# A change to a kernel

A Trainium2 kernel in Tile. Each change is traced through the code before it is run; then its result is given, and at the end why.

## The inputs

From the reference program:

~~~python
kernel_name = 'mk_gnn_resnorm_d1_gnn_r8_db2771'
_drawn_inputs = setup_inputs
def setup_inputs(seed: int=0):
    np.random.seed(seed)
    _w = jnp.asarray
    def _rec_inputs():
        import jax
        import jax.numpy as jnp
        _gk = jax.random.key(seed)
        x = -0.000202 + 1 * jax.random.normal(jax.random.fold_in(_gk, 1), (6250, 128), jnp.float32)
        _s = jax.random.randint(jax.random.fold_in(_gk, 2), (100000,), 0, 6250, jnp.int32)
        _d = jax.random.randint(jax.random.fold_in(_gk, 3), (100000,), 0, 6250, jnp.int32)
        _loop = jnp.arange(6250, dtype=jnp.int32)
        src = jnp.concatenate([_s, _d, _loop])
        dst = jnp.concatenate([_d, _s, _loop])
        _o = jnp.argsort(dst, stable=True)
        src = src[_o]
        dst = dst[_o]
        edge_attr_128 = -6.47781e-05 + 0.999943 * jax.random.normal(jax.random.fold_in(_gk, 11), (206250, 128), jnp.float32)
        return (x, src, dst, edge_attr_128)
    x, src, dst, edge_attr_128 = _rec_inputs()
    def _L0_gnn_setup():
        import jax, jax.numpy as jnp
        import numpy as np
        N_NODES = 6250
        N_EDGES = 200000
        DIM_H = 128
        N_HEADS = 8
        OUT_DIM = DIM_H // N_HEADS
        key = jax.random.key(seed)
        ks = jax.random.split(key, 7)
        scale = 1.0 / np.sqrt(DIM_H)
        return {'h': jax.random.normal(ks[0], (N_NODES, DIM_H), dtype=jnp.float32), 'edge_attr': jax.random.normal(ks[1], (N_EDGES, DIM_H), dtype=jnp.float32), 'WQ': jax.random.normal(ks[2], (DIM_H, DIM_H), dtype=jnp.float32) * scale, 'WK': jax.random.normal(ks[3], (DIM_H, DIM_H), dtype=jnp.float32) * scale, 'WV': jax.random.normal(ks[4], (DIM_H, DIM_H), dtype=jnp.float32) * scale, 'WE': jax.random.normal(ks[5], (DIM_H, DIM_H), dtype=jnp.float32) * scale, 'edge_index': jax.random.randint(ks[6], (2, N_EDGES), 0, N_NODES, dtype=jnp.int64)}
    _L0_gnn_all = _L0_gnn_setup()
    _L0_gnn_in = {k: v for k, v in _L0_gnn_all.items() if k in ('WQ', 'WK', 'WV', 'WE')}
    del _L0_gnn_all
    return {'x': x, 'src': src, 'dst': dst, 'edge_attr_128': edge_attr_128, 'L0_gnn_WQ': _L0_gnn_in['WQ'], 'L0_gnn_WK': _L0_gnn_in['WK'], 'L0_gnn_WV': _L0_gnn_in['WV'], 'L0_gnn_WE': _L0_gnn_in['WE']}
def setup_inputs(seed=0):
    import zlib
    import numpy as np
    out = dict(_drawn_inputs(seed))
    spreads = {}
    factors = {}
    for name, (base, spread) in spreads.items():
        noise = np.random.default_rng([zlib.crc32(name.encode()), seed]).standard_normal(out[name].shape)
        drawn = base * np.exp(spread * noise) if base else spread * noise
        out[name] = jnp.asarray(drawn.astype(out[name].dtype))
    for name, factor in factors.items():
        out[name] = (out[name] * factor).astype(out[name].dtype)
    return out
~~~

## The kernel

This version passes the check below.

~~~python
from contextlib import ExitStack
import concourse.bass as bass
import concourse.tile as tile
from concourse import mybir
from concourse.bass import ds
from concourse._compat import with_exitstack
F32 = mybir.dt.float32
I32 = mybir.dt.int32
BF16 = mybir.dt.bfloat16
U8 = mybir.dt.uint8
AF = mybir.ActivationFunctionType
ALU = mybir.AluOpType
AX = mybir.AxisListType
P = 128
N, E, D, H, DH = 6250, 206250, 128, 8, 16
NT = (E + P - 1) // P
EPAD = NT * P
B = 4
G = 4
HW = 64
HALF = 16
DRIFT = 24
LEFT, RIGHT = 1, 1
XC = LEFT + N + RIGHT
MW = D + H
CH = 8
GB = 13
XB = 12
LOCK = XB + 6
STEP = 3
GLEAD = 2
OHB = 3
TAIL = 8
NX = 7
LAST = NT - TAIL
QL = N // P
HEAD = 132
NG = (NT + G - 1) // G
AHEAD = 2
EB = 6
SLAG = 2
WT = 8
RC = 16
NJ = (NT + WT - 1) // WT
QW = 42
QP = 3
QROWS = QP * QW
QLOOK = 3
QREG = 16
COL0 = 26
COLP = (5, 2)
COLN = 16
COLV = 80
COLL = 8
RING = 4096
SUMS = 8
XT_AT = RING + P
NB = (N + P - 1) // P
def cut_batches():
    out, t = [], 0
    while t < NT:
        k = B
        if t >= NT - TAIL:
            k = 2 if NT - t > 3 else 1
        out.append(range(t, t + k))
        t += k
    return out
def column_tiles():
    batches = cut_batches()
    at = (COL0 + k * COLP[0] // COLP[1] for k in range(len(batches)))
    return [batches[b][-1] for b in at if b < len(batches) and batches[b][-1] < NT - TAIL - 4 * B]
def col_runs(v):
    n = len(column_tiles()) * (P - COLV, COLV)[v]
    return -(-n // (COLN * P))
def column_runs(srcT, v):
    import numpy as np
    cols = srcT.reshape(NT, P)[column_tiles()]
    cols = (cols[:, :P - COLV], cols[:, P - COLV:])[v].ravel()
    runs = np.zeros((col_runs(v) * P, COLN), cols.dtype)
    runs.ravel()[:len(cols)] = cols
    return np.ascontiguousarray(runs.reshape(col_runs(v), P, COLN).transpose(1, 0, 2).reshape(P, -1))
def pair_of(t):
    return (t // (2 * G), t // G % 2) if t < LAST else (NT, 1)
def pair_start(k):
    return (2 * k * G * N + NT // 2) // NT - DRIFT
def window_start(t):
    k, half = pair_of(t)
    return QL * P + HW if k == NT else pair_start(k) + HALF * half
def q_built(j):
    return min(NB, (j * N // NJ + 3 * P - 1) // P)
@with_exitstack
def edge_attention(ctx: ExitStack, tc: tile.TileContext, x, xT, srcT, srcA, srcV, dstT, dstB, dst0, bnd, loB, onB, eaT,
                   wq, wkv, we, out, kv, qtab, qs, relD, relO):
    nc = tc.nc
    cp = ctx.enter_context(tc.tile_pool(name="const", bufs=1))
    xz = cp.tile([P, XC, 2], F32, name="xz")
    xT_sb = xz[:, :, 0]
    C0 = min(NT, HEAD)
    src_sb = [cp.tile([P, C0], I32, name="src0"), cp.tile([P, max(1, NT - C0)], I32, name="src1")]
    nc.sync.dma_start(src_sb[0], srcT[:, :C0])
    wkv_sb = cp.tile([D, 2 * D], F32, name="wkv_sb")
    nc.scalar.dma_start(wkv_sb, wkv)
    wq_sb = cp.tile([D, D], F32, name="wq_sb")
    we_sb = cp.tile([D, D], F32, name="we_sb")
    nc.scalar.dma_start(we_sb, we)
    nc.scalar.dma_start(wq_sb, wq)
    steps5 = cp.tile([P, HW], BF16, name="steps5")
    nc.sync.dma_start(steps5, onB)
    ones = cp.tile([P, 1], F32, name="ones")
    nc.vector.memset(ones, 1.0)
    iota_f = cp.tile([P, P], F32, name="iota_f")
    shift = cp.tile([P, 3 * P], F32, name="shift")
    ident = cp.tile([P, P], F32, name="ident")
    onehots = [cp.tile([P, 2, B, P], F32, name=f"onehot{i}") for i in range(OHB)]
    cnt_i = cp.tile([1, 1], I32, name="cnt_i")
    batches = cut_batches()
    nbat = len(batches)
    col_batches = [t // B for t in column_tiles()]
    col_at = [cp.tile([P, col_runs(v), COLN], I32, name=f"col_at{v}") for v in range(2)]
    def src_col(t):
        return src_sb[0][:, t:t + 1] if t < C0 else src_sb[1][:, t - C0:t - C0 + 1]
    with ExitStack() as fast:
        ip = fast.enter_context(tc.tile_pool(name="init", bufs=1))
        ep = fast.enter_context(tc.tile_pool(name="edges", bufs=EB))
        cuts = [XC * i // NX for i in range(NX + 1)]
        for i, (a, b) in enumerate(zip(cuts, cuts[1:])):
            st = ep.tile([P, CH * P], F32, name="ea")
            nc.sync.dma_start(st[:, :b - a], xT[:, a:b])
            if i % 2:
                nc.vector.tensor_copy(xT_sb[:, a:b], st[:, :b - a])
            else:
                nc.scalar.copy(xT_sb[:, a:b], st[:, :b - a])
        lo_sb = ip.tile([P, 2, 2], I32, name="lo_sb")
        nc.scalar.dma_start(lo_sb, loB.rearrange("(g p) h -> p g h", p=P))
        io_i = ip.tile([P, 3 * P], I32, name="io_i")
        nc.gpsimd.iota(io_i, pattern=[[1, 3 * P]], base=-P, channel_multiplier=-1)
        io2 = ip.tile([P, P], I32, name="io2")
        nc.gpsimd.iota(io2, pattern=[[1, P]], base=0, channel_multiplier=0)
        nc.vector.tensor_scalar(shift[:HW], io_i[:HW], 0, None, op0=ALU.is_equal)
        nc.vector.tensor_scalar(shift[HW:], io_i[HW:], HALF - HW, None, op0=ALU.is_equal)
        nc.vector.tensor_scalar(ident, io_i[:, P:2 * P], 0, None, op0=ALU.is_equal)
        for h in range(2):
            for tl in onehots:
                nc.vector.memset(tl[:, h, :, HW - HW * h:P - HW * h], 0.0)
        nc.vector.tensor_copy(iota_f, io2)
        dB_sb = [ip.tile([P, WT * P], I32, name="dB_sb", bufs=1)]
        nc.scalar.dma_start(dB_sb[0][:min(P, NJ)], dstB[:min(P, NJ)])
        bnd_c = ip.tile([P, (NJ + P - 1) // P], I32, name="bnd_c")
        nc.scalar.dma_start(bnd_c, bnd[1:].rearrange("o (g p) -> p (o g)", p=P))
        starts = ip.tile([1, NJ], I32, name="starts")
        nc.scalar.dma_start(starts, dst0)
        bnd_r = ip.tile([1, NJ], I32, name="bnd_r")
        nc.scalar.dma_start(bnd_r, bnd[:1, :NJ])
        nc.vector.tensor_tensor(starts, starts, bnd_r, op=ALU.min)
        nc.vector.tensor_scalar(starts, starts, QP, None, op0=ALU.mult)
        third = ip.tile([P, 1], I32, name="third")
        nc.gpsimd.iota(third, pattern=[[0, 1]], base=0, channel_multiplier=21846)
        nc.vector.tensor_scalar(third, third, 16, None, op0=ALU.arith_shift_right)
        node = ip.tile([P, 1], F32, name="node")
        nc.vector.tensor_copy(node, third)
        cn = ip.tile([P, 16], F32, name="cn")
        nc.vector.memset(cn, 0.0)
        counts = []
        def count(rows, cl, vals, hi):
            nc.vector.tensor_scalar(cl, vals, 0.0, float(hi), op0=ALU.max, op1=ALU.min)
            nc.vector.tensor_tensor(cl, cl, vals, op=ALU.is_equal)
            nc.vector.tensor_reduce(cn[:rows, len(counts):len(counts) + 1], cl, axis=AX.X, op=ALU.add)
            counts.append(rows)
        counted = []
        def from_window(i):
            a, k = i * P, min(P, NJ - i * P)
            if i == len(dB_sb):
                dB_sb.append(ip.tile([P, WT * P], I32, name="dB_sb", bufs=1))
                nc.sync.dma_start(dB_sb[i][:k], dstB[a:a + k])
            d = dB_sb[i]
            w = ip.tile([P, 1], F32, name="wq0", bufs=2)
            nc.vector.tensor_tensor(w[:k], d[:k, :1], bnd_c[:k, i:i + 1], op=ALU.min)
            r = ip.tile([P, WT * P], BF16, name="relq", bufs=1)
            nc.vector.tensor_scalar(r[:k], d[:k], w[:k], None, op0=ALU.subtract)
            nc.sync.dma_start(relD[a:a + k], r[:k])
            cl = ep.tile([P, CH * P], F32, name="ea")
            u = ip.tile([P, 2, WT * P], BF16, name="relo", bufs=1)
            nc.vector.tensor_tensor(u[:k, 0].rearrange("p (h e) -> p h e", h=2),
                                    d[:k].rearrange("p (h e) -> p h e", h=2),
                                    lo_sb[:k, i, :, None].to_broadcast([k, 2, WT * P // 2]), op=ALU.subtract)
            nc.sync.dma_start(relO[0, a:a + k], u[:k, 0])
            nc.vector.tensor_tensor(cl[:k], u[:k, 0], u[:k, 0], op=ALU.mult)
            v = ip.tile([P, WT * P], BF16, name="relv", bufs=1)
            nc.scalar.copy(u[:k, 1], cl[:k])
            nc.sync.dma_start(relO[1, a:a + k], u[:k, 1])
            nc.vector.tensor_tensor(v[:k], cl[:k], u[:k, 1], op=ALU.subtract)
            nc.sync.dma_start(relO[2, a:a + k], v[:k])
            counted.append((k, u, r))
        def count_window():
            k, u, r = counted.pop(0)
            cl = ep.tile([P, CH * P], F32, name="ea")
            count(k, cl[:k], r[:k], QW - 1)
            count(k, cl[:k], u[:k, 0], HW - 1)
        def late_loads():
            if NT > C0:
                nc.sync.dma_start(src_sb[1], srcT[:, C0:])
        def count_inside():
            nc.vector.tensor_reduce(cn[:, :1], cn, axis=AX.X, op=ALU.add)
            pc = psT.tile([1, 1], F32, name="pc", tag="oT")
            nc.tensor.matmul(pc, cn[:, :1], ones, start=True, stop=True)
            nc.vector.tensor_copy(cnt_i, pc)
        gp = fast.enter_context(tc.tile_pool(name="gather", bufs=GB))
        wp = fast.enter_context(tc.tile_pool(name="work", bufs=3))
        sp = fast.enter_context(tc.tile_pool(name="sums", bufs=7))
        psE = fast.enter_context(tc.tile_pool(name="psE", bufs=1, space=bass.MemoryType.PSUM))
        psQ = fast.enter_context(tc.tile_pool(name="psQ", bufs=1, space=bass.MemoryType.PSUM))
        psT = fast.enter_context(tc.tile_pool(name="psT", bufs=2, space=bass.MemoryType.PSUM))
        psA = fast.enter_context(tc.tile_pool(name="psA", bufs=2, space=bass.MemoryType.PSUM))
        psO = fast.enter_context(tc.tile_pool(name="psO", bufs=1, space=bass.MemoryType.PSUM))
        rows5 = [cp.tile([P, WT * P], BF16, name=f"rows5{i}") for i in range(3)]
        for tl in rows5:
            nc.vector.memset(tl, 1.0)
        def pair_bank(i, name, shape):
            pool, tag = ((psE, "eps"), (psT, "oT"), (psQ, "qps"), (psT, "oT"))[i % 4]
            return pool.tile(shape, F32, name=name, tag=tag)
        KB = 4
        def table(b0):
            st = ep.tile([P, CH * P], F32, name="ea").rearrange("p (k f) -> p k f", k=KB)
            blocks = range(b0, min(NB, b0 + KB))
            for b in blocks:
                n = min(P, N - b * P)
                ps = pair_bank(b, "kvacc", [P, 2 * D])
                made = nc.tensor.matmul(ps[:n], xT_sb[:, LEFT + b * P:LEFT + b * P + n], wkv_sb,
                                        start=True, stop=True)
                if b % 2:
                    nc.vector.tensor_copy(st[:n, b - b0, :], ps[:n])
                else:
                    nc.scalar.copy(st[:n, b - b0, :], ps[:n])
            full = [b for b in blocks if (b + 1) * P <= N]
            if full:
                nc.sync.dma_start(
                    kv[b0 * P:(b0 + len(full)) * P].rearrange("(b p) f -> p b f", p=P),
                    st[:, :len(full), :])
            if len(full) < len(blocks):
                b = blocks[-1]
                nc.sync.dma_start(kv[b * P:N], st[:N - b * P, b - b0, :])
            return made
        manual = []
        xbs, stores, norms, pending, ready, finished, loaded_x = {}, [], [], [], [], [], set()
        built, qwork, loaded, regs, rels = [], [], {}, [], {}
        def q_rows(q):
            n = min(P, N - q * P)
            ps = psT.tile([P, D], F32, name="qrows", tag="oT")
            nc.tensor.matmul(ps[:n], xT_sb[:, LEFT + q * P:LEFT + q * P + n], wq_sb, start=True, stop=True)
            yield ps
            st = wp.tile([P, QP, D], BF16, name="qst", bufs=2)
            r1 = wp.tile([P, D], F32, name="qr1", bufs=2)
            yield nc.vector.tensor_copy(st[:n, 0, :], ps[:n])
            yield nc.vector.tensor_tensor(r1[:n], ps[:n], st[:n, 0, :], op=ALU.subtract)
            yield nc.vector.tensor_copy(st[:n, 1, :], r1[:n])
            yield nc.vector.tensor_tensor(st[:n, 2, :], r1[:n], st[:n, 1, :], op=ALU.subtract)
            nc.sync.dma_start(qs[q * P * QP:(q * P + n) * QP].rearrange("(p s) f -> p s f", s=QP), st[:n])
            built.append(q)
        def build_q(until, now):
            while qwork or (now and len(built) < until):
                if not qwork:
                    qwork.append(q_rows(len(built)))
                if next(qwork[0], None) is None:
                    qwork.pop()
                if not now:
                    break
        def load_q(j):
            if j >= NJ or j in loaded:
                return
            if j % QREG == 0:
                regs[:] = nc.values_load_multi_w_load_instructions(
                    starts[0:1, j:min(NJ, j + QREG)], engines=(mybir.EngineType.SP,),
                    min_val=0, max_val=(N - QW) * QP,
                    skip_runtime_bounds_check_because="starts are bounded by bnd")[1]
            loaded[j] = wp.tile([QROWS, D], BF16, name="qw", bufs=QLOOK + 2)
            nc.sync.dma_start(loaded[j], qs[ds(regs[j % QREG], QROWS), :])
        def load_rel(c):
            if c in rels or c * RC >= NT:
                return
            n = min(RC, NT - c * RC) * P
            rels[c] = wp.tile([QROWS, RC * P], BF16, name="relb", bufs=2)
            nc.sync.dma_start(rels[c][:, :n], relD.rearrange("j e -> (j e)")[None, c * RC * P:c * RC * P + n]
                              .to_broadcast([QROWS, n]))
        chunks, aggs, sums, st8, expanded = {}, {}, {}, {}, {}
        ohs, ohTs = {}, {}
        def load_chunk(c):
            if c in chunks or c * CH >= NT:
                return
            n = min(CH, NT - c * CH) * P
            tl = ep.tile([P, CH * P], F32, name="ea")
            nc.sync.dma_start(tl[:, :n], eaT[:, c * CH * P:c * CH * P + n])
            chunks[c] = tl
        def ea_tiles(t, n):
            load_chunk(t // CH)
            j = t % CH * P
            return chunks[t // CH][:, j:j + n * P]
        def lag(b):
            return max(STEP, 12 - (b - LOCK) // 16)
        col_tiles, xz_bytes = {}, xz.rearrange("p n z -> p (n z)").bitcast(U8)
        used = [0]
        copied, projected = [0, 0], []
        share = [P - COLV, COLV]
        ahead, read, at_hand = [[], []], [0, 0], [None, None]
        def addresses(v):
            while len(ahead[v]) < 2 and read[v] < len(col_batches) * share[v]:
                r = read[v] // COLN
                read[v] += COLN
                ahead[v].append(nc.values_load_multi_w_load_instructions(
                    col_at[v][r % P:r % P + 1, r // P],
                    engines=((mybir.EngineType.Activation, mybir.EngineType.DVE)[v],),
                    min_val=XT_AT + 8 * LEFT - 4, max_val=XT_AT + 8 * (LEFT + N - 1),
                    skip_runtime_bounds_check_because="edges name nodes")[1])
        def column(at, n, dt):
            at = at.with_bounds(min_val=XT_AT + 8 * LEFT - 4, max_val=XT_AT + 8 * (LEFT + N - 1),
                                guaranteed_mod_val=0, out_of_modulus=4)
            return xz_bytes[:, ds(at - XT_AT, n)].bitcast(dt)
        def due(b, v, part):
            n = int((b + part - 1 - COL0 + COLL) * COLP[1] * share[v] / COLP[0] + 1e-6) // (1 + v) * (1 + v)
            return min(n, len(col_batches) * share[v])
        def copy(v):
            c, (k, i) = copied[v] % COLN, divmod(copied[v], share[v])
            if c == 0:
                addresses(v)
                at_hand[v] = ahead[v].pop(0)
            copied[v] += 1 + v
            if k not in col_tiles:
                col_tiles[k] = wp.tile([P, P], F32, name="xcol", bufs=6)
            to, at = col_tiles[k], at_hand[v]
            if v:
                i += share[0]
                nc.vector.tensor_tensor(to.bitcast(I32)[:, i:i + 2], column(at[c], 8, I32),
                                        column(at[c + 1], 8, I32), op=ALU.bitwise_or)
            else:
                nc.scalar.copy(to[:, i:i + 1], column(at[c], 4, F32))
        def columns(b, part=1.0):
            while copied[0] < due(b, 0, part):
                copy(0)
        def run(b, part):
            if due(b, 1, part) - copied[1] >= COLN // 2:
                for i in range(COLN // 2):
                    if i == COLN // 4:
                        yield
                    if copied[1] < len(col_batches) * share[1]:
                        copy(1)
        def project_columns(b):
            if b not in col_batches:
                return
            g = gathered[b]
            k = col_batches.index(b)
            pk = psT.tile([P, 2 * D], F32, name="colkv", tag="oT")
            nc.tensor.matmul(pk, col_tiles.pop(k), wkv_sb, start=True, stop=True)
            projected.append((g, pk))
        def place_columns():
            while projected:
                g, pk = projected.pop()
                nc.scalar.copy(g[:, B - 1, :], pk)
        def gather(b, made=None):
            rows, f = (x, D) if b < XB else (kv, 2 * D)
            g = gp.tile([P, B, 2 * D], F32, name="kvrows")
            for i, t in enumerate(batches[b]):
                if b in col_batches and i == B - 1:
                    continue
                k = min(P, (E - t * P + 63) // 64 * 64)
                if k < P:
                    nc.vector.memset(g[k:, i, :], 0.0)
                ins = nc.gpsimd.indirect_dma_start(
                    out=g[:k, i, :f], out_offset=None, in_=rows,
                    in_offset=bass.IndirectOffsetOnAxis(ap=src_col(t)[:k], axis=0))
                if i == 0 and b >= LOCK:
                    made = expanded[b - lag(b)]
                if i == 0 and made is not None:
                    tc.add_manual_dep(ins.ins, made.ins.name,
                                      mybir.DependencyInfo(mybir.DependencyClass.Sync, mybir.DependencyReason.DATA),
                                      reason="gathers keep to TensorE's pace")
            return g
        def project(g, n):
            pt = psT.tile([P, B, P], F32, name="xtps", tag="oT")
            for i in range(n):
                nc.tensor.transpose(pt[:, i, :], g[:, i, :D], ident)
            xgT = wp.tile([P, B, P], F32, name="xgT", tag="kq", bufs=2)
            nc.scalar.copy(xgT[:, :n], pt[:, :n])
            for i in range(0, n, 2):
                k = min(2, n - i)
                pk = pair_bank(i // 2, "kvps", [P, 2, 2 * D])
                for j in range(k):
                    nc.tensor.matmul(pk[:, j, :], xgT[:, i + j, :], wkv_sb, start=True, stop=True)
                nc.scalar.copy(g[:, i:i + k, :], pk[:, :k, :])
        def pairs(b):
            return 2 if b % 2 == 0 and b + 1 < nbat and batches[b + 1][-1] < LAST else 1
        def load_rows(c):
            if c < NJ and c not in rows_in:
                rows_in.add(c)
                nc.sync.dma_start(rows5[c % 3][:3], relO[:, c])
        marks, rows_in = {}, set()
        def stage_0(b):
            if b in ohs:
                return
            t0, n, k = batches[b][0], len(batches[b]), pairs(b)
            m = psO.tile([P, 2 * B, HW], F32, name="marks")
            for i in range(n if k == 1 else 2 * B):
                e0 = (t0 + i) % WT * P
                nc.tensor.matmul(m[:, i, :], rows5[(t0 + i) // WT % 3][:, e0:e0 + P], steps5, start=True, stop=True)
            oh = onehots[used[0] % OHB]
            used[0] += 1
            h = pair_of(t0)[1]
            for i in range(k):
                ohs[b + i] = oh[:, h + i]
            marks[b] = m, oh, h, n, k
        def mark(b):
            if b not in marks:
                return
            m, oh, h, n, k = marks.pop(b)
            base = oh[:, h, :n, HW * h:HW * h + HW]
            if k == 2:
                (p_, *dims) = [list(x) for x in base.ap]
                base = bass.AP(tensor=base.tensor, offset=base.offset, ap=[p_, [B * P + HW, 2], *dims])
                m = m.rearrange("p (k b) w -> p k b w", k=2)
            else:
                m = m[:, :n]
            nc.scalar.activation(base, m, AF.Relu)
        def stage_0t(b):
            if b in ohTs:
                return
            t0, n, k = batches[b][0], len(batches[b]), pairs(b)
            ohT = wp.tile([QROWS, 2 * B * P], BF16, name="onehotT", bufs=3)
            e0 = t0 % RC * P
            w = n * P if k == 1 else 2 * B * P
            nc.vector.tensor_scalar(ohT[:, :w], rels[t0 // RC][:, e0:e0 + w], node[:QROWS], None,
                                    op0=ALU.is_equal)
            for i in range(k):
                ohTs[b + i] = ohT[:, i * B * P:i * B * P + n * P]
        def stage_a(b, g):
            t0, n = batches[b][0], len(batches[b])
            if b < XB:
                project(g, n)
            ohT = ohTs.pop(b)
            pq = psQ.tile([P, B, D], F32, name="qps")
            for i in range(n):
                expanded[b] = nc.tensor.matmul(pq[:, i, :], ohT[:, i * P:i * P + P], loaded[t0 // WT],
                                               start=True, stop=True)
            pe = psE.tile([P, B, D], F32, name="eps")
            ea = ea_tiles(t0, n)
            for i in range(n):
                nc.tensor.matmul(pe[:, i, :], ea[:, i * P:i * P + P], we_sb, start=True, stop=True)
            st8[b] = [n, g, pq, pe]
        def products(b):
            n, g, pq, pe = st8[b]
            t0 = wp.tile([P, B, D], F32, name="kq", bufs=2)
            nc.vector.tensor_tensor(t0[:, :n], g[:, :n, :D], pq[:, :n], op=ALU.mult)
            yield
            nc.vector.tensor_tensor(t0[:, :n], t0[:, :n], pe[:, :n], op=ALU.mult)
            st8[b] = [n, g, t0]
        def scores(b):
            n, g, t0 = st8[b]
            sc = wp.tile([P, B, H], F32, name="sc")
            nc.vector.tensor_reduce(sc[:, :n], t0[:, :n].rearrange("p b (h d) -> p b h d", h=H),
                                    axis=AX.X, op=ALU.add)
            yield
            nc.vector.tensor_scalar(sc[:, :n], sc[:, :n], -20.0, 20.0, op0=ALU.max, op1=ALU.min)
            st8[b] = [n, g, sc]
        def weigh(b):
            n, g, sc = st8[b]
            m = wp.tile([P, B, MW], F32, name="msg")
            nc.scalar.activation(m[:, :n, D:], sc[:, :n], AF.Exp, scale=0.25)
            st8[b] = [n, g, m]
        def windows(q):
            return [(k, pair_start(k) - q * P) for k in range(min(NT, LAST + 2 * G - 1) // (2 * G))
                    if -HW - HALF < pair_start(k) - q * P < P]
        def add_windows(ps, q, first, stop):
            parts = windows(q)
            for i, (k, s) in enumerate(parts):
                nc.tensor.matmul(ps, shift[:, P - s:2 * P - s], sums[k // 2][:, k % 2],
                                 start=first and i == 0, stop=stop and i == len(parts) - 1)
        fins = {}
        def finish(q):
            ps = psT.tile([P, MW], F32, name="finps", tag="oT")
            add_windows(ps, q, True, True)
            if q % 2 == 0:
                fins[q] = sp.tile([P, 2, MW], F32, name="fin", bufs=2)
            fin = fins[q - q % 2]
            nc.scalar.copy(fin[:, q % 2], ps)
            if q % 2:
                q -= 1
                pending.append(layernorm(nc, sp, fins.pop(q), xbs.pop(q), out, q, 2, stores))
        def messages(b):
            n, g, m = st8[b]
            nc.vector.tensor_tensor(
                m[:, :n, :D].rearrange("p b (h d) -> p b h d", h=H),
                g[:, :n, D:].rearrange("p b (h d) -> p b h d", h=H),
                m[:, :n, D:, None].to_broadcast([P, n, H, DH]), op=ALU.mult)
        def stage_c(b):
            (n, g, m), oh = st8.pop(b), ohs.pop(b)
            for i in range(n):
                t = batches[b][i]
                k, half = pair_of(t)
                q = t * N // NT // P
                if q % 2 == 0 and q < NB and q not in loaded_x:
                    loaded_x.add(q)
                    xbs[q] = load_x(nc, sp, x, q, min(2, NB - q))
                final = k == NT
                u = k if final else k // 2
                first = u not in aggs
                if first:
                    aggs[u] = psA.tile([P, 2, MW], F32, name="agg")
                    if final:
                        add_windows(aggs[u][:, 0], QL, True, False)
                tail = k == NT if t == NT - 1 else pair_of(t + 1)[0] != k
                nc.tensor.matmul(aggs[u][:, 0 if final else k % 2], oh[:, i, :], m[:, i, :],
                                 start=not final and t % (2 * G) == 0, stop=tail)
                if tail and final:
                    norms.extend(pending)
                    pending.clear()
                    while norms:
                        fill()
                    norms.append(layernorm(nc, sp, aggs.pop(u)[:, :1], xbs.pop(QL), out, QL, 1, stores))
                elif tail and (k % 2 == 1 or t == LAST - 1):
                    sums[u] = sp.tile([P, 2, MW], F32, name="sum", bufs=SUMS)
                    nc.scalar.copy(sums[u][:, :k % 2 + 1], aggs.pop(u)[:, :k % 2 + 1])
                    while len(finished) < QL and all(v // 2 <= u for v, _ in windows(len(finished))):
                        ready.append(len(finished))
                        finished.append(u)
        gathered = {b: gather(b) for b in range(2)}
        for b0 in range(0, NB, KB):
            made = table(b0)
            if b0 < 4 * KB:
                a = XC * b0 // (4 * KB)
                nc.vector.memset(xz[:, a:XC * (b0 + KB) // (4 * KB), 1], 0.0)
            if b0 == 2 * KB:
                load_chunk(0)
            for b in range(len(gathered), min(XB, nbat)):
                if (b - 2 if b < 5 else b) * KB > b0:
                    break
                gathered[b] = gather(b, made=made)
        assert len(gathered) == min(XB, nbat)
        from_window(0)
        build_q(q_built(QLOOK + 2), True)
        for v in range(2):
            nc.sync.dma_start(col_at[v], (srcA, srcV)[v].rearrange("p (r c) -> p r c", c=COLN))
            nc.vector.tensor_scalar(col_at[v], col_at[v], 8, XT_AT + 8 * LEFT, op0=ALU.mult, op1=ALU.add)
        odd = col_at[1].rearrange("p r (c z) -> p (r c) z", z=2)[:, :, 1]
        nc.vector.tensor_scalar(odd, odd, 4, None, op0=ALU.subtract)
        load_rel(0)
        load_rows(0)
        load_rows(1)
        for j in range(QLOOK):
            load_q(j)
        def fill(rows=True):
            if qwork and rows:
                build_q(0, False)
            elif norms and next(norms[0], None) is None:
                norms.pop(0)
        held = []
        for b in range(nbat + 4):
            on = b < nbat
            if b >= XB and not manual:
                manual.append(fast.enter_context(tc.manual_schedule()))
            held += [(b + SLAG, store) for store in stores]
            stores.clear()
            if held and (held[0][0] <= b or b >= nbat):
                held.pop(0)[1]()
            if b < nbat:
                load_chunk(batches[b][0] // CH + EB - 3)
                load_rel(batches[b][0] // RC + 1)
                if batches[b][0] % WT == 0:
                    load_rows(batches[b][0] // WT + 1)
                load_q(batches[b][0] // WT + QLOOK)
                g = gathered.pop(b)
                if b == min(XB, nbat - 1):
                    late_loads()
                if b == 14:
                    from_window(1)
                if b == 12:
                    count_window()
                if b == 24:
                    count_window()
                if b == 0:
                    stage_0t(0)
                if b:
                    stage_0(b - 1)
                stage_a(b, g)
                if b + GLEAD < nbat and b + GLEAD not in gathered:
                    gathered[b + GLEAD] = gather(b + GLEAD)
            if b == nbat:
                stage_0(b - 1)
            norms.extend(pending)
            pending.clear()
            for _ in range(len(ready) if b >= nbat - 2 else 1):
                if ready:
                    finish(ready.pop(0))
            made = products(b - 1) if 0 <= b - 1 < nbat else iter(())
            summed = scores(b - 2) if 0 <= b - 2 < nbat else iter(())
            next(made, None)
            for _ in run(b, 0.5) if on else ():
                fill(False)
            fill(False)
            next(made, None)
            next(summed, None)
            for _ in run(b, 1.0) if on else ():
                fill()
            if b + 1 < nbat and (b % 2 or b + 1 >= nbat - TAIL):
                stage_0t(b + 1)
            fill()
            fill()
            next(summed, None)
            if 0 <= b - 3 < nbat:
                messages(b - 3)
            if 0 <= b - 2 < nbat:
                weigh(b - 2)
            place_columns()
            mark(b - 1)
            if b < nbat:
                columns(b)
            if 0 <= b - 3 < nbat:
                stage_c(b - 3)
            if b < nbat:
                project_columns(b + GLEAD)
                build_q(q_built(min(NJ - 1, batches[b][0] // WT + QLOOK + 2)), True)
                if not qwork and len(built) < q_built(
                        min(NJ - 1, batches[min(nbat - 1, b + 3)][0] // WT + QLOOK + 2)):
                    qwork.append(q_rows(len(built)))
                    next(qwork[0])
            if b == min(60, nbat):
                count_inside()
            if b == min(80, nbat + 1):
                inside = nc.values_load(cnt_i[0:1, 0:1], min_val=0, max_val=2 * EPAD,
                                        skip_runtime_bounds_check_because="two counts of EPAD edges")
        assert not ready and len(finished) == QL
        while norms:
            fill()
        for store in [f for _, f in held] + stores:
            store()
    with tc.If(inside != 2 * E):
        any_order(tc, x, xT_sb, srcT, dstT, eaT, wq_sb, we_sb, iota_f, out, kv, qtab)
@with_exitstack
def any_order(ctx, tc, x, xT_sb, srcT, dstT, eaT, wq_sb, we_sb, iota_f, out, kv, qtab):
    nc = tc.nc
    ap = ctx.enter_context(tc.tile_pool(name="any", bufs=1))
    lp = ctx.enter_context(tc.tile_pool(name="anyl", bufs=2))
    ps1 = ctx.enter_context(tc.tile_pool(name="anyps", bufs=2, space=bass.MemoryType.PSUM))
    for b in range(NB):
        n = min(P, N - b * P)
        ps = ps1.tile([P, D], F32, name="qtps")
        nc.tensor.matmul(ps[:n], xT_sb[:, LEFT + b * P:LEFT + b * P + n], wq_sb, start=True, stop=True)
        st = lp.tile([P, D], F32, name="qts")
        nc.scalar.copy(st[:n], ps[:n])
        nc.sync.dma_start(qtab[b * P:b * P + n], st[:n])
    acc = ap.tile([P, NB, MW], F32, name="acc")
    nc.vector.memset(acc, 0.0)
    with tc.For_i(0, NT, 1) as t:
        ea = lp.tile([P, P], F32, name="aea")
        nc.sync.dma_start(ea, eaT[:, ds(t * P, P)])
        si = lp.tile([P, 1], I32, name="asi")
        nc.sync.dma_start(si, srcT[:, ds(t, 1)])
        di = lp.tile([P, 1], I32, name="adi")
        nc.sync.dma_start(di, dstT[:, ds(t, 1)])
        df = lp.tile([P, 1], F32, name="adf")
        nc.vector.tensor_copy(df, di)
        qi = lp.tile([P, 1], I32, name="aqi")
        nc.vector.tensor_scalar(qi, df, 0.0, None, op0=ALU.max)
        g = lp.tile([P, 2 * D], F32, name="ag")
        nc.gpsimd.indirect_dma_start(out=g[:], out_offset=None, in_=kv,
                                     in_offset=bass.IndirectOffsetOnAxis(ap=si[:, 0:1], axis=0))
        gq = lp.tile([P, D], F32, name="agq")
        nc.gpsimd.indirect_dma_start(out=gq[:], out_offset=None, in_=qtab,
                                     in_offset=bass.IndirectOffsetOnAxis(ap=qi[:, 0:1], axis=0))
        pe = ps1.tile([P, D], F32, name="aeps")
        nc.tensor.matmul(pe, ea, we_sb, start=True, stop=True)
        nc.vector.tensor_tensor(gq, gq, g[:, :D], op=ALU.mult)
        nc.vector.tensor_tensor(gq, gq, pe, op=ALU.mult)
        sc = lp.tile([P, H], F32, name="asc")
        nc.vector.tensor_reduce(sc, gq.rearrange("p (h d) -> p h d", h=H), axis=AX.X, op=ALU.add)
        nc.vector.tensor_scalar(sc, sc, -20.0, 20.0, op0=ALU.max, op1=ALU.min)
        m = lp.tile([P, MW], F32, name="amsg")
        nc.scalar.activation(m[:, D:], sc, AF.Exp, scale=0.25)
        nc.vector.tensor_tensor(m[:, :D].rearrange("p (h d) -> p h d", h=H),
                                g[:, D:].rearrange("p (h d) -> p h d", h=H),
                                m[:, D:, None].to_broadcast([P, H, DH]), op=ALU.mult)
        dq = lp.tile([P, NB], F32, name="adq")
        nc.vector.tensor_scalar(dq, iota_f[:, :NB], -float(P), df, op0=ALU.mult, op1=ALU.add)
        oh = lp.tile([P, NB, P], F32, name="aoh", bufs=1)
        nc.vector.tensor_tensor(oh, iota_f[:, None, :].to_broadcast([P, NB, P]),
                                dq[:, :, None].to_broadcast([P, NB, P]), op=ALU.is_equal)
        for b0 in range(0, NB, 3):
            k = min(3, NB - b0)
            pa = ps1.tile([P, 3, MW], F32, name="aagg")
            for b in range(k):
                nc.tensor.matmul(pa[:, b, :], oh[:, b0 + b, :], m, start=True, stop=True)
            nc.vector.tensor_tensor(acc[:, b0:b0 + k, :], acc[:, b0:b0 + k, :], pa[:, :k, :], op=ALU.add)
    for b in range(NB):
        stores = []
        for _ in layernorm(nc, lp, acc[:, b:b + 1, :], load_x(nc, lp, x, b, 1), out, b, 1, stores):
            pass
        stores[0]()
def load_x(nc, sp, x, q, k):
    n = min(P, N - q * P)
    xb = sp.tile([P, k, D], F32, name="xb", bufs=2)
    nc.sync.dma_start(xb[:n], x[q * P:q * P + (k - 1) * P + n].rearrange("(b p) f -> p b f", p=n))
    return xb
def layernorm(nc, sp, agg, xb, out, q, k, stores):
    n = min(P, N - q * P)
    def new(name, *w):
        return sp.tile([P, k, *w], F32, name=name, bufs=2)
    rz, h, st, mv, v, y, vh, w = (new(*a) for a in (
        ("rz", H), ("h", D), ("st", 6), ("mv", 2), ("v", 1), ("y", 1), ("vh", 1), ("w", 1)))
    vec = nc.vector
    yield vec.tensor_scalar(rz[:n], agg[:n, :, D:], 1e-6, None, op0=ALU.add)
    yield vec.reciprocal(rz[:n], rz[:n])
    yield vec.tensor_tensor(h[:n].rearrange("p b (h d) -> p b h d", h=H),
                            agg[:n, :, :D].rearrange("p b (h d) -> p b h d", h=H),
                            rz[:n, :, :, None].to_broadcast([n, k, H, DH]), op=ALU.mult)
    yield vec.tensor_tensor(h[:n], h[:n], xb[:n], op=ALU.add)
    for i in range(k):
        yield vec.bn_stats(st[:n, i], h[:n, i])
    for i in range(k):
        yield vec.bn_aggr(mv[:n, i], st[:n, i])
    yield vec.tensor_scalar(v[:n], mv[:n, :, 1:2], 1e-5, None, op0=ALU.add)
    yield vec.tensor_scalar(y[:n].bitcast(I32), v[:n].bitcast(I32), -0.5, float(0x5F3759DF),
                            op0=ALU.mult, op1=ALU.add)
    yield vec.tensor_scalar(vh[:n], v[:n], -0.5, None, op0=ALU.mult)
    for _ in range(3):
        yield vec.tensor_tensor(w[:n], y[:n], y[:n], op=ALU.mult)
        yield vec.tensor_tensor(w[:n], w[:n], vh[:n], op=ALU.mult)
        yield vec.scalar_tensor_tensor(y[:n], w[:n], 1.5, y[:n], op0=ALU.add, op1=ALU.mult)
    for i in range(k):
        yield vec.tensor_scalar(h[:n, i], h[:n, i], mv[:n, i, 0:1], y[:n, i], op0=ALU.subtract, op1=ALU.mult)
    stores.append(lambda: nc.sync.dma_start(
        out[q * P:q * P + (k - 1) * P + n].rearrange("(b p) f -> p b f", p=n), h[:n]))
def on_rows():
    import ml_dtypes
    import numpy as np
    j = np.arange(HW, dtype=np.float32)
    c = 1 - j * j
    hi = c.astype(ml_dtypes.bfloat16)
    rows = np.zeros((P, HW), ml_dtypes.bfloat16)
    rows[:5] = [2 * j, -np.ones_like(j), -np.ones_like(j), hi, c - hi.astype(np.float32)]
    return rows
def kernel(x, src, dst, edge_attr_128, L0_gnn_WQ, L0_gnn_WK, L0_gnn_WV, L0_gnn_WE):
    import numpy as np
    import concourse.bacc as bacc
    from concourse.bass_utils import run_bass_kernel_spmd
    x = np.ascontiguousarray(x)
    src, dst, ea = np.asarray(src), np.asarray(dst), np.asarray(edge_attr_128)
    xT = np.zeros((D, XC), x.dtype)
    xT[:, LEFT:LEFT + N] = x.T
    srcT = np.zeros(EPAD, src.dtype)
    srcT[:E] = src
    dstT = np.full(EPAD, -1, dst.dtype)
    dstT[:E] = dst
    eaT = np.zeros((D, EPAD), ea.dtype)
    eaT[:, :E] = ea.T
    arrays = {
        "x": x,
        "xT": xT,
        "srcT": np.ascontiguousarray(srcT.reshape(NT, P).T),
        "srcA": column_runs(srcT, 0),
        "srcV": column_runs(srcT, 1),
        "dstT": np.ascontiguousarray(dstT.reshape(NT, P).T),
        "dstB": np.concatenate([dstT, np.full(NJ * WT * P - EPAD, -1, dst.dtype)]).reshape(NJ, WT * P),
        "dst0": np.ascontiguousarray(dstT[None, ::WT * P]),
        "bnd": np.broadcast_to(
            np.array([min(N, P * q_built(j)) - QW for j in range((NJ + P - 1) // P * P)], np.int32),
            (2, (NJ + P - 1) // P * P)).copy(),
        "loB": np.array([window_start(min(g, NG - 1) * G) for g in range((NJ + P - 1) // P * P * 2)],
                        np.int32).reshape(-1, 2),
        "onB": on_rows(),
        "eaT": eaT,
        "wq": np.ascontiguousarray(L0_gnn_WQ),
        "wkv": np.ascontiguousarray(np.concatenate([np.asarray(L0_gnn_WK), np.asarray(L0_gnn_WV)], 1)),
        "we": np.ascontiguousarray(L0_gnn_WE),
    }
    nc = bacc.Bacc("TRN2", target_bir_lowering=False, num_devices=1, dynamic_dma_scratch_size=RING)
    args = {k: nc.dram_tensor(k, a.shape, mybir.dt.from_np(a.dtype), kind="ExternalInput").ap()
            for k, a in arrays.items()}
    args["out"] = nc.dram_tensor("out", (N, D), F32, kind="ExternalOutput").ap()
    args["kv"] = nc.dram_tensor("kv", (N, 2 * D), F32, kind="Internal").ap()
    args["qs"] = nc.dram_tensor("qs", (N * QP, D), BF16, kind="Internal").ap()
    args["relO"] = nc.dram_tensor("relO", (3, NJ, WT * P), BF16, kind="Internal").ap()
    args["relD"] = nc.dram_tensor("relD", (NJ, WT * P), BF16, kind="Internal").ap()
    args["qtab"] = nc.dram_tensor("qtab", (N, D), F32, kind="Internal").ap()
    with tile.TileContext(nc) as tc:
        edge_attention(tc, **args)
    r = run_bass_kernel_spmd(nc, [arrays], core_ids=[0])
    return r.results[0]["out"]
~~~

## The check

Each version is built for the chip and then run in the instruction-level simulator with its race detector on. The run must end, and the outputs must be finite and agree with the reference within bounds. A version can fail by a data race, a semaphore race, a deadlock, NaN or inf, wrong values, a read of memory that it has not written, or a refusal by the build. The simulator fills memory that was never written with NaN and refuses most reads of bytes that still belong to an earlier tile. Tile gives a tile its slot at its first write; tiles of one tag take their slots in the order in which the code first writes them, while other ready work may be reordered; a deadlock over slots is found when the kernel is built. The race detector takes semaphore waits and drains, with what follows from them, as order. Queue order serves between TensorE's matmuls and transposes, except in the row-tile case below; on another engine it does not order a compute instruction's write after an earlier compute instruction's read, whatever the distance. It also counts as data races, when nothing orders them, two engines on one PSUM bank and 32-partition quadrant, reads included; two matmuls from different row tiles of one tiling mode into one bank and quadrant; and two Pool instructions in which different Q7 cores both read or both write the same 16 partitions, the cores being counted from each operand's start partition. A wait on an engine's compute instruction covers its earlier compute instructions. Most reads of SBUF or PSUM bytes last written under another tensor's name are refused, padding included.

## Change 1, to the kernel above

~~~diff
--- before.py
+++ after.py
@@ -48,11 +48,12 @@
 QLOOK = 3
 QREG = 16
 COL0 = 26
-COLP = (5, 2)
+COLP = (5,2)
 COLN = 16
 COLV = 80
 COLL = 8
 RING = 4096
+MR = 3 * WT + 2
 SUMS = 8
 XT_AT = RING + P
 NB = (N + P - 1) // P
@@ -104,7 +105,7 @@
     we_sb = cp.tile([D, D], F32, name="we_sb")
     nc.scalar.dma_start(we_sb, we)
     nc.scalar.dma_start(wq_sb, wq)
-    steps5 = cp.tile([P, HW], BF16, name="steps5")
+    steps5 = cp.tile([MR, WT * HW], BF16, name="steps5")
     nc.sync.dma_start(steps5, onB)
     ones = cp.tile([P, 1], F32, name="ones")
     nc.vector.memset(ones, 1.0)
@@ -183,13 +184,13 @@
             nc.vector.tensor_tensor(u[:k, 0].rearrange("p (h e) -> p h e", h=2),
                                     d[:k].rearrange("p (h e) -> p h e", h=2),
                                     lo_sb[:k, i, :, None].to_broadcast([k, 2, WT * P // 2]), op=ALU.subtract)
-            nc.sync.dma_start(relO[0, a:a + k], u[:k, 0])
+            nc.sync.dma_start(relO[a:a + k, 0], u[:k, 0])
             nc.vector.tensor_tensor(cl[:k], u[:k, 0], u[:k, 0], op=ALU.mult)
             v = ip.tile([P, WT * P], BF16, name="relv", bufs=1)
             nc.scalar.copy(u[:k, 1], cl[:k])
-            nc.sync.dma_start(relO[1, a:a + k], u[:k, 1])
+            nc.sync.dma_start(relO[a:a + k, 1], u[:k, 1])
             nc.vector.tensor_tensor(v[:k], cl[:k], u[:k, 1], op=ALU.subtract)
-            nc.sync.dma_start(relO[2, a:a + k], v[:k])
+            nc.sync.dma_start(relO[a:a + k, 2], v[:k])
             counted.append((k, u, r))
         def count_window():
             k, u, r = counted.pop(0)
@@ -207,12 +208,11 @@
         gp = fast.enter_context(tc.tile_pool(name="gather", bufs=GB))
         wp = fast.enter_context(tc.tile_pool(name="work", bufs=3))
         sp = fast.enter_context(tc.tile_pool(name="sums", bufs=7))
-        psE = fast.enter_context(tc.tile_pool(name="psE", bufs=1, space=bass.MemoryType.PSUM))
-        psQ = fast.enter_context(tc.tile_pool(name="psQ", bufs=1, space=bass.MemoryType.PSUM))
+        psE = fast.enter_context(tc.tile_pool(name="psE", bufs=2, space=bass.MemoryType.PSUM))
+        psQ = fast.enter_context(tc.tile_pool(name="psQ", bufs=2, space=bass.MemoryType.PSUM))
         psT = fast.enter_context(tc.tile_pool(name="psT", bufs=2, space=bass.MemoryType.PSUM))
         psA = fast.enter_context(tc.tile_pool(name="psA", bufs=2, space=bass.MemoryType.PSUM))
-        psO = fast.enter_context(tc.tile_pool(name="psO", bufs=1, space=bass.MemoryType.PSUM))
-        rows5 = [cp.tile([P, WT * P], BF16, name=f"rows5{i}") for i in range(3)]
+        rows5 = [cp.tile([MR, P], BF16, name=f"rows5{i}") for i in range(3)]
         for tl in rows5:
             nc.vector.memset(tl, 1.0)
         def pair_bank(i, name, shape):
@@ -390,16 +390,17 @@
         def load_rows(c):
             if c < NJ and c not in rows_in:
                 rows_in.add(c)
-                nc.sync.dma_start(rows5[c % 3][:3], relO[:, c])
+                nc.sync.dma_start(rows5[c % 3][:3 * WT], relO[c].rearrange("r (t e) -> (r t) e", t=WT))
         marks, rows_in = {}, set()
         def stage_0(b):
             if b in ohs:
                 return
             t0, n, k = batches[b][0], len(batches[b]), pairs(b)
-            m = psO.tile([P, 2 * B, HW], F32, name="marks")
-            for i in range(n if k == 1 else 2 * B):
-                e0 = (t0 + i) % WT * P
-                nc.tensor.matmul(m[:, i, :], rows5[(t0 + i) // WT % 3][:, e0:e0 + P], steps5, start=True, stop=True)
+            m = psT.tile([P, 2 * B, HW], F32, name="marks", tag="oT")
+            n_ = n if k == 1 else 2 * B
+            i0 = t0 % WT
+            nc.tensor.matmul(m[:, :n_].rearrange("p t w -> p (t w)"), rows5[t0 // WT % 3],
+                             steps5[:, i0 * HW:(i0 + n_) * HW], start=True, stop=True)
             oh = onehots[used[0] % OHB]
             used[0] += 1
             h = pair_of(t0)[1]
@@ -564,7 +565,6 @@
                 if batches[b][0] % WT == 0:
                     load_rows(batches[b][0] // WT + 1)
                 load_q(batches[b][0] // WT + QLOOK)
-                g = gathered.pop(b)
                 if b == min(XB, nbat - 1):
                     late_loads()
                 if b == 14:
@@ -575,18 +575,14 @@
                     count_window()
                 if b == 0:
                     stage_0t(0)
-                if b:
-                    stage_0(b - 1)
-                stage_a(b, g)
+                for u in range(b, min(nbat, b + (1 if b < XB else 2))):
+                    if u in gathered:
+                        stage_0t(u)
+                        stage_a(u, gathered.pop(u))
                 if b + GLEAD < nbat and b + GLEAD not in gathered:
                     gathered[b + GLEAD] = gather(b + GLEAD)
-            if b == nbat:
-                stage_0(b - 1)
             norms.extend(pending)
             pending.clear()
-            for _ in range(len(ready) if b >= nbat - 2 else 1):
-                if ready:
-                    finish(ready.pop(0))
             made = products(b - 1) if 0 <= b - 1 < nbat else iter(())
             summed = scores(b - 2) if 0 <= b - 2 < nbat else iter(())
             next(made, None)
@@ -597,8 +593,9 @@
             next(summed, None)
             for _ in run(b, 1.0) if on else ():
                 fill()
-            if b + 1 < nbat and (b % 2 or b + 1 >= nbat - TAIL):
-                stage_0t(b + 1)
+            ahead_t = b + 1 if b + 1 < XB else b + 2
+            if ahead_t < nbat and (ahead_t % 2 == 0 or ahead_t >= nbat - TAIL):
+                stage_0t(ahead_t)
             fill()
             fill()
             next(summed, None)
@@ -606,10 +603,19 @@
                 messages(b - 3)
             if 0 <= b - 2 < nbat:
                 weigh(b - 2)
+            while qwork and b > XB:
+                build_q(0, False)
             place_columns()
-            mark(b - 1)
+            if 0 < b <= nbat:
+                stage_0(b - 1)
             if b < nbat:
                 columns(b)
+            mark(b - 1)
+            for _ in range(len(ready) if b >= nbat - 2 else 1):
+                if ready:
+                    finish(ready.pop(0))
+            if b == min(60, nbat):
+                count_inside()
             if 0 <= b - 3 < nbat:
                 stage_c(b - 3)
             if b < nbat:
@@ -619,12 +625,11 @@
                         min(NJ - 1, batches[min(nbat - 1, b + 3)][0] // WT + QLOOK + 2)):
                     qwork.append(q_rows(len(built)))
                     next(qwork[0])
-            if b == min(60, nbat):
-                count_inside()
             if b == min(80, nbat + 1):
                 inside = nc.values_load(cnt_i[0:1, 0:1], min_val=0, max_val=2 * EPAD,
                                         skip_runtime_bounds_check_because="two counts of EPAD edges")
         assert not ready and len(finished) == QL
+        norms.extend(pending)
         while norms:
             fill()
         for store in [f for _, f in held] + stores:
@@ -731,9 +736,11 @@
     j = np.arange(HW, dtype=np.float32)
     c = 1 - j * j
     hi = c.astype(ml_dtypes.bfloat16)
-    rows = np.zeros((P, HW), ml_dtypes.bfloat16)
-    rows[:5] = [2 * j, -np.ones_like(j), -np.ones_like(j), hi, c - hi.astype(np.float32)]
-    return rows
+    rows = np.zeros((3 * WT + 2, WT, HW), ml_dtypes.bfloat16)
+    for t in range(WT):
+        rows[t, t], rows[WT + t, t], rows[2 * WT + t, t] = 2 * j, -1, -1
+    rows[3 * WT], rows[3 * WT + 1] = hi, c - hi.astype(np.float32)
+    return rows.reshape(-1, WT * HW)
 def kernel(x, src, dst, edge_attr_128, L0_gnn_WQ, L0_gnn_WK, L0_gnn_WV, L0_gnn_WE):
     import numpy as np
     import concourse.bacc as bacc
@@ -774,7 +781,7 @@
     args["out"] = nc.dram_tensor("out", (N, D), F32, kind="ExternalOutput").ap()
     args["kv"] = nc.dram_tensor("kv", (N, 2 * D), F32, kind="Internal").ap()
     args["qs"] = nc.dram_tensor("qs", (N * QP, D), BF16, kind="Internal").ap()
-    args["relO"] = nc.dram_tensor("relO", (3, NJ, WT * P), BF16, kind="Internal").ap()
+    args["relO"] = nc.dram_tensor("relO", (NJ, 3, WT * P), BF16, kind="Internal").ap()
     args["relD"] = nc.dram_tensor("relD", (NJ, WT * P), BF16, kind="Internal").ap()
     args["qtab"] = nc.dram_tensor("qtab", (N, D), F32, kind="Internal").ap()
     with tile.TileContext(nc) as tc:
~~~

### Trace

1. Hunks.
- `MR = 26`; `steps5` becomes [26, 512] bf16, `rows5` [26, 128]; `relO` becomes (NJ, 3, 1024), with its three stores and `load_rows` re-indexed; `on_rows` is block-diagonal.
- `psE`, `psQ` go to bufs=2; `psO` is removed; `marks` moves to `psT`, tag "oT", written by one matmul.
- Loop: from b = XB, `stage_a` runs one batch ahead; `stage_0t` is called for u and `ahead_t`.
- `while qwork` drain added; `stage_0`, `mark`, `finish`, `count_inside` move later.
- `norms.extend(pending)` added after the loop.

2. PSUM banks. psE 2, psQ 2, psT 2, psA 2 (`agg` 2×136×4 = 1088 B, one bank each): 8 of 8. `marks` is 8×64×4 = 2048 B, one bank, 512 columns, the matmul limit in the Trainium skill's page "PSUM — Partial Sum Buffer". SBUF shrinks: `rows5` drops 3×1792 B, `steps5` gains 896 B.

3. The marks product. `(r t) e` puts part r of tile t at row 8r+t, for the parts u, hi(u²), lo. Rows 24 and 25 keep the `memset` 1.0. `steps5` has 2j at [t, t], −1 at [8+t, t] and [16+t, t], and hi and remainder of 1−j² at rows 24, 25. Column (t, j) gives 2ju − u² + 1 − j² = 1 − (u−j)², as before. Both operands are bf16 in SBUF, 26 partitions from partition 0. `onB` is (26, 512), matching the tile.

4. Slices. NT = 1612, LAST = 1604. Batches 0–400 have 4 tiles; 401 = 1604–5, 402 = 1606–7, 403 = 1608–9, 404 = 1610, 405 = 1611; nbat = 406. Even b < 400 has k = 2, t0 % 8 = 0, columns 0:512. b = 400 has k = 1, i0 = 0, n = 4. Tail: i0 = 4, 6 with n = 2, then 0, 2, 3. Every i0 + n ≤ 8, so one `rows5` buffer holds the batch.

5. `rows5` reuse. At even b, `load_rows(b/2+1)` overwrites the buffer of chunk b/2−2. Its reader `stage_0(b−4)` was written at iteration b−3, so the write follows the read in program order on one tile. In the tail, chunk 201 is loaded at b = 400 and goes into buffer 0, which held chunk 198, read at iteration 397. Chunks from 128 need `from_window(1)`, written at b = 14.

6. Run-ahead at b = 12 (XB). The start-up code gathers 0–11; gather(12) and gather(13) are written at b = 10, 11. At b = 12, u = 12 and 13 both run: two `qps` and two `eps` tiles. Tile qps(11) is read by `products(11)` later in this same iteration. So qps(11), qps(12), qps(13) are three tiles on two slots in written order. Can this close a cycle? The manual schedule is entered at the top of b = 12: `if b >= XB and not manual`.

7. TensorE order at b = 12: pq(12), pe(12), pq(13), pe(13). qps(11) holds one slot and qps(12) takes the other (qps(10) was read at b = 11). pq(13) needs the slot of qps(11), freed by VectorE's `products(11)`. That needs g(11), pq(11), pe(11), all written at b = 11, and a "kq" slot. `project(11)` wrote xgT(11) under tag "kq", and TensorE consumed it at b = 11. kq order: t0(9), xgT(11), t0(10), t0(11). t0(11) takes the slot that t0(10) does not hold, already free. What stands before `products(11)` on VectorE at b = 12 is `count_window()` and `stage_0t(12)`/`(13)`. `count_window` takes an "ea" slot and reads `r`, `u`. "ea" has 6 slots. Chunks 6–9 are live and chunk 5 was consumed at b = 11, so `cl` fits. `stage_0t(12)` was done at b = 10 (`ahead_t` = 11 is odd, skipped). At b = 11, `ahead_t` = 13 is odd, also skipped, so the previous clause is wrong: `stage_0t(12)` is first written at b = 12. It covers 12 and 13 and needs `rels[3]`, loaded at b = 8. "onehotT" has 3 slots, with earlier ones consumed. VectorE waits on nothing behind pq(13), so in this iteration the wait resolves.

8. Steady state. At iteration b, `stage_a(b+1)` is written, then `products(b−1)`. Live qps tiles at that point are b−1 (read later in this iteration), b (read at b+1) and the new b+1: again three on two slots. TensorE's pq(b+1) waits for `products(b−1)`, which is written after it but is VectorE's first work of the iteration. Those instructions need pq(b−1), pe(b−1), g(b−1) and the kq slot of t0(b−3), read by `scores(b−3)` at b−1. Between the two product instructions come `run` copies and `fill(False)` layernorm steps. These depend on earlier iterations: `xcol` has 6 slots, and stores were issued earlier. In written instruction order no engine cycle forms. How `manual_schedule` treats a tile whose slot is freed by a later-written instruction is not printed. The passing code, with bufs=1, wrote `stage_a(b)` before `products(b−1)`, two tiles on one slot. The argument rests on the dependency walk above, and that code only shows the ordering is buildable.

9. Inputs of `stage_a(b+1)`. `loaded[(b+1)//2]` is within QLOOK = 3. The ea chunk and `rels` are loaded ahead: `ahead_t` = b+2 needs rel (b+2)//4 ≤ b//4+1. With "relb" bufs=2, `load_rel(c+1)` at b = 4c takes the slot of rel c−1, last read at b = 4c−4. Column tiles: `project_columns(b+2)` is written at the end of b and `place_columns` at b+1, while `stage_a(b+2)` at b+1 only records g. `products(b+2)` reads g at b+3, after the copy. `gathered[b+2]` still exists at the end of b. `expanded[b − lag]` has lag ≥ 3, and b+2−3 is set.

10. "oT" with two slots, per iteration: the two unconditional `fill()` calls release `qrows`; `place_columns` releases `colkv`; `marks` is written and read by `mark`; `finps` is copied at once; `pc`; then `colkv` and `qrows` are both held into the next iteration. Both are read before `marks` is written. For b ≤ 12 the three `fill()` calls give three of the four reads of `qrows`... `ps` is read only by the first two steps, so it is released. `build_q(..., True)` may write another `qrows` while `colkv` is held: the other slot serves, and its readers follow at once. `marks` and `qrows` are separate tiles, each read by one engine.

11. One-hots. `mark(b−1)` stays before `stage_c(b−3)`. With OHB = 3, the buffer rewritten belongs to three marks ago. In the tail, mark(405) reuses the buffer of 402, read by `stage_c(402)` at b = 405, before b = 406.

12. `finish` follows `norms.extend(pending)`, as before, and precedes `stage_c`. Pending norms join in the next iteration, as before the change, and `xbs[q]` was loaded earlier. QL = 48; finish(47) must precede the final tile at b = 408. Readiness comes from the sums at t ≤ 1603 (`stage_c(400)`, b = 403), and b ≥ 404 drains `ready`. The final `stage_c` flushes `pending` before its own layernorm. "sum" slots: the timing shifts by under one iteration, and `finish` is still written before `stage_c`'s new sum. `count_inside` at b = 60 follows both counts.

13. Weighing. Arithmetic, shapes and bank count hold, and no slot cycle was found in the written order. The riskiest point is three qps/eps tiles on two slots, closed by `products(b - 1)` depending only on earlier iterations. Next is `marks` sharing "oT", closed by the two unconditional `fill()` calls and `place_columns()`. The forecast is a pass, with a build-time slot deadlock as the main residual risk.

Verdict before the run: it passes the check (chance of passing: 66 in 100).

### Result

The version passed the check. It also gave the right result on a Trainium2 chip.

## Why change 1 passed

A near version deadlocked:

~~~text
DeadlockException: Deadlock detected!
Tile finps_6907 (needed by I-6908, InstMatmult from kernel.py::473) is waiting for a slot of tag 'oT' of pool 'psT' (bufs=2); all of that tag's slots are held by colkv_6877, marks_6882.
Tile kvrows_8578 (needed by I-8581, InstDMACopy from kernel.py::366) is waiting for a slot of tag 'kvrows' (without tag= or offset=, a tile's tag is its name) of pool 'gather' (bufs=13); all of that tag's slots are held by kvrows_6137, kvrows_6322, kvrows_6531, kvrows_6710, kvrows_6894, kvrows_7084, kvrows_7259, kvrows_7468, kvrows_7645, kvrows_7824, kvrows_8001, kvrows_8178, kvrows_8387.
[cut]
~~~

From that version to this one:

~~~diff
--- before.py
+++ after.py
@@ -576,6 +576,4 @@
                 if b == 0:
                     stage_0t(0)
-                if b:
-                    stage_0(b - 1)
                 for u in range(b, min(nbat, b + (1 if b < XB else 2))):
                     if u in gathered:
@@ -584,11 +582,6 @@
                 if b + GLEAD < nbat and b + GLEAD not in gathered:
                     gathered[b + GLEAD] = gather(b + GLEAD)
-            if b == nbat:
-                stage_0(b - 1)
             norms.extend(pending)
             pending.clear()
-            for _ in range(len(ready) if b >= nbat - 2 else 1):
-                if ready:
-                    finish(ready.pop(0))
             made = products(b - 1) if 0 <= b - 1 < nbat else iter(())
             summed = scores(b - 2) if 0 <= b - 2 < nbat else iter(())
@@ -611,8 +604,17 @@
             if 0 <= b - 2 < nbat:
                 weigh(b - 2)
+            while qwork and b > XB:
+                build_q(0, False)
             place_columns()
-            mark(b - 1)
+            if 0 < b <= nbat:
+                stage_0(b - 1)
             if b < nbat:
                 columns(b)
+            mark(b - 1)
+            for _ in range(len(ready) if b >= nbat - 2 else 1):
+                if ready:
+                    finish(ready.pop(0))
+            if b == min(60, nbat):
+                count_inside()
             if 0 <= b - 3 < nbat:
                 stage_c(b - 3)
@@ -624,10 +626,9 @@
                     qwork.append(q_rows(len(built)))
                     next(qwork[0])
-            if b == min(60, nbat):
-                count_inside()
             if b == min(80, nbat + 1):
                 inside = nc.values_load(cnt_i[0:1, 0:1], min_val=0, max_val=2 * EPAD,
                                         skip_runtime_bounds_check_because="two counts of EPAD edges")
         assert not ready and len(finished) == QL
+        norms.extend(pending)
         while norms:
             fill()
~~~

The tightest place is tag "oT" of `psT`: `marks` moved onto it, `bufs=2`, shared with `colkv`, `qrows`, `finps` and `pc`, among others. The deciding rule comes from the check's description and the message: tiles of one tag are first written in code order, and a tile keeps its slot until its reads finish.

`colkv` is written at the end of one iteration and read by `place_columns()` in the next. In the near version `stage_0(b - 1)` and `finish` stood at the top of the iteration, so `colkv`, `marks` and `finps` needed three slots. The message shows this: finps_6907 waits while colkv_6877 and marks_6882 hold both. Their readers, `place_columns()` and `mark(b - 1)`, run on ScalarE, written after `nc.scalar.copy(fin[:, q % 2], ps)`, which waits for `finps`. The `kvrows` wait is likely a consequence.

This version writes `place_columns()`, `stage_0(b - 1)`, `mark(b - 1)`, then `finish`, so every earlier holder's reader is written before `marks` or `finps` asks. The two unconditional `fill()` calls do the same for `qrows`, now that `stage_0(b - 1)` is written after them; dropping `while qwork and b > XB` alone is not run. The original kernel also had `finish` early, but `marks` sat in `psO`, so `finps` met only `colkv` and, at times, a carried-over `qrows`, whose readers run on VectorE and do not wait behind the `finps` copy. The near version's deadlock is the build's and gives no program. This version also ran correctly on a chip.

The trace in hindsight. Step 10 decided it: `colkv` is read before `marks` is written, and `marks` before `finps`.

False steps:
- Step 1 says `count_inside` moves later; it moves earlier, from the end of the iteration to before `stage_c(b - 3)`.
- Step 7, "`stage_0t(12)` was done at b = 10": the step itself corrects this to b = 12.
- Step 8 calls `products(b - 1)` VectorE's first work of the iteration; at b = 14 `from_window(1)` and at b = 24 `count_window()` are written before it.
- Step 10, "the three `fill()` calls give three of the four reads": `fill(False)` does not advance `qwork` and `run` yields nothing for b ≤ 12, so two calls advance it. They are the two reads of `ps`, so the release holds.


Step 8 rested on unprinted `manual_schedule` behaviour; the pass settles that three `qps` tiles on two slots build.

To carry over. When a PSUM tile moves onto a tag that other tiles share, list that tag's tiles in written order, including those carried over from the previous iteration. At each new tile, check that a slot can be freed by a reader that is not queued behind the new tile's own reader on the same engine.
